# A change to a kernel

A Trainium2 kernel in Tile for eight cores. Each change is traced through the code before it is run; then its result is given, and at the end why.

## The inputs

From the reference program:

~~~python
kernel_name = 'mk_macaron_d1_jaxref_r4_257eb4'
_drawn_inputs = setup_float32
def setup_float32(seed: int=0):
    np.random.seed(seed)
    _w = jnp.asarray
    def _L0_attn_setup():
        import jax, jax.numpy as jnp
        import numpy as np
        MASK_VAL = -1000000000.0
        D_MODEL = 256
        N_HEADS = 16
        key = jax.random.key(0)
        ks = jax.random.split(key, 7)
        b, n, d = (2, 512, D_MODEL)
        def xavier(k, shape):
            fan_in, fan_out = (shape[1], shape[0])
            lim = float(np.sqrt(6.0 / (fan_in + fan_out)))
            return jax.random.uniform(k, shape, jnp.float32, -lim, lim)
        return {'x': jax.random.normal(ks[0], (b, n, d), jnp.float32), 'Wq': xavier(ks[1], (d, d)), 'bq': jnp.zeros((d,), jnp.float32), 'Wkv': xavier(ks[2], (2 * d, d)), 'bkv': jnp.zeros((2 * d,), jnp.float32), 'Wo': xavier(ks[3], (d, d)), 'bo': jnp.zeros((d,), jnp.float32)}
    _L0_attn_in = _L0_attn_setup()
    def _L0_ffn_setup():
        import jax, jax.numpy as jnp
        import numpy as np
        CAPACITY_FACTOR = 1.25
        key = jax.random.key(0)
        ks = jax.random.split(key, 6)
        B, S, H, E = (4, 1024, 256, 8)
        scale = 1.0 / np.sqrt(H)
        return {'tokens': jax.random.normal(ks[0], (B, S, H), dtype=jnp.float32), 'gate_w': jax.random.normal(ks[1], (E, H), dtype=jnp.float32) * scale, 'w1': jax.random.normal(ks[2], (E, H, H), dtype=jnp.float32) * scale, 'b1': jax.random.normal(ks[3], (E, H), dtype=jnp.float32) * 0.01, 'w2': jax.random.normal(ks[4], (E, H, H), dtype=jnp.float32) * scale, 'b2': jax.random.normal(ks[5], (E, H), dtype=jnp.float32) * 0.01}
    _L0_ffn_in = _L0_ffn_setup()
    _d = {'L0_attn_x': _L0_attn_in['x'], 'L0_attn_Wq': _L0_attn_in['Wq'], 'L0_attn_bq': _L0_attn_in['bq'], 'L0_attn_Wkv': _L0_attn_in['Wkv'], 'L0_attn_bkv': _L0_attn_in['bkv'], 'L0_attn_Wo': _L0_attn_in['Wo'], 'L0_attn_bo': _L0_attn_in['bo'], 'L0_ffn_gate_w': _L0_ffn_in['gate_w'], 'L0_ffn_w1': _L0_ffn_in['w1'], 'L0_ffn_b1': _L0_ffn_in['b1'], 'L0_ffn_w2': _L0_ffn_in['w2'], 'L0_ffn_b2': _L0_ffn_in['b2']}
    _x0 = _d['L0_attn_x']
    _d['L0_attn_x'] = jax.random.normal(jax.random.fold_in(jax.random.key(0), 1), (8, 1024, 256), dtype=_x0.dtype)
    del _x0
    return _d
def setup_float32(seed=0):
    import zlib
    import numpy as np
    out = dict(_drawn_inputs(seed))
    spreads = {'L0_attn_bq': (0.0, 0.8), 'L0_attn_bkv': (0.0, 0.1), 'L0_attn_bo': (0.0, 0.1)}
    factors = {}
    for name, (base, spread) in spreads.items():
        noise = np.random.default_rng([zlib.crc32(name.encode()), seed]).standard_normal(out[name].shape)
        drawn = base * np.exp(spread * noise) if base else spread * noise
        out[name] = jnp.asarray(drawn.astype(out[name].dtype))
    for name, factor in factors.items():
        out[name] = (out[name] * factor).astype(out[name].dtype)
    return out
def setup_inputs():
    return {k: jnp.asarray(v).astype(jnp.bfloat16) for k, v in setup_float32(0).items()}
~~~

## The kernel

This version passes the check below.

~~~python
from concourse import mybir, bass
from concourse.masks import make_identity
BF = mybir.dt.bfloat16
F32 = mybir.dt.float32
I32 = mybir.dt.int32
AF = mybir.ActivationFunctionType
ALU = mybir.AluOpType
AX = mybir.AxisListType
RANKS = [list(range(8))]
EPS = 1e-5
CAP = 1280.0
def input_shard_spec():
    return {"L0_attn_x": (("core_a", "core_b", "hbm"), None, None)}
class K:
    pass
def load_all(k):
    nc, c = k.nc, k.const
    ins = k.ins
    x = ins["L0_attn_x"]
    k.xs = [c.tile([128, 2, 256], BF, name=f"xs{u}") for u in range(4)]
    k.wq = c.tile([128, 2, 256], BF, name="wq")
    k.wkv = c.tile([128, 4, 256], BF, name="wkv")
    k.wo = c.tile([128, 2, 256], BF, name="wo")
    k.gate = c.tile([8, 256], BF, name="gate")
    k.brow = c.tile([1, 4, 256], BF, name="brow")
    warm = c.tile([1, 2], F32, name="warm")
    nc.gpsimd.memset(warm[:], 0.0)
    def ldx(u, eng):
        eng.dma_start(out=k.xs[u][:], in_=x[0, 256 * u:256 * u + 256, :].rearrange("(t p) d -> p t d", p=128))
    wkv = ins["L0_attn_Wkv"][:, :].rearrange("(o p) i -> p o i", p=128)
    ldx(0, nc.sync)
    nc.scalar.dma_start(out=k.wq[:], in_=ins["L0_attn_Wq"][:, :].rearrange("(o p) i -> p o i", p=128))
    nc.sync.dma_start(out=k.wkv[:, 0:2], in_=wkv[:, 0:2])
    nc.scalar.dma_start(out=k.brow[:, 0, :], in_=ins["L0_attn_bq"][None, :])
    nc.scalar.dma_start(out=k.brow[:, 1:3, :], in_=ins["L0_attn_bkv"][None, :].rearrange("a (t d) -> a t d", t=2))
    nc.scalar.activation(warm[:], warm[:], AF.Exp)
    ldx(1, nc.sync)
    nc.sync.dma_start(out=k.wkv[:, 2:4], in_=wkv[:, 2:4])
    nc.sync.dma_start(out=k.gate[:], in_=ins["L0_ffn_gate_w"][:, :])
    nc.sync.dma_start(out=k.wo[:], in_=ins["L0_attn_Wo"][:, :].rearrange("(o p) i -> p o i", p=128))
    nc.sync.dma_start(out=k.brow[:, 3, :], in_=ins["L0_attn_bo"][None, :])
    ldx(2, nc.sync)
    ldx(3, nc.sync)
def constants(k):
    nc, c = k.nc, k.const
    k.ident = c.tile([128, 128], BF, name="ident")
    make_identity(nc, k.ident[:])
    k.ones = c.tile([128, 128], BF, name="ones")
    nc.vector.memset(k.ones[:], 1.0)
    k.mhalf = c.tile([128, 2], F32, name="mhalf")
    nc.vector.memset(k.mhalf[:], -0.5)
    k.wqT = c.tile([128, 2, 16, 32], BF, name="wqT")
    k.wkT = c.tile([128, 2, 16, 32], BF, name="wkT")
    nc.vector.memset(k.wqT[:], 0.0)
    nc.vector.memset(k.wkT[:], 0.0)
    k.pad = c.tile([1, 2, 16, 32], BF, name="pad")
    nc.gpsimd.memset(k.pad[:], 0.0)
    nc.gpsimd.memset(k.pad[:, 1, :, 16:17], 1.0)
    k.mask = c.tile([128, 192], BF, name="mask")
    nc.gpsimd.memset(k.mask[:], 1.0)
    for (p0, c0) in ((0, 0), (64, 0), (64, 64), (0, 128)):
        nc.gpsimd.affine_select(out=k.mask[p0:p0 + 64, c0:c0 + 64], in_=k.mask[p0:p0 + 64, c0:c0 + 64],
                                compare_op=ALU.is_ge, fill=0.0, base=0, pattern=[[1, 64]], channel_multiplier=-1)
    k.zer = c.tile([1, 512], BF, name="zer")
    nc.vector.memset(k.zer[:], 0.0)
    k.wvT = c.tile([128, 2, 256], BF, name="wvT")
    k.woT = c.tile([128, 2, 264], BF, name="woT")
    k.wgl = c.tile([128, 2, 8], BF, name="wgl")
    k.cm1 = c.tile([128, 8], F32, name="cm1")
    k.cm2 = c.tile([128, 8], F32, name="cm2")
    nc.vector.memset(k.cm1[:], 0.0)
    nc.vector.memset(k.cm2[:], 0.0)
    k.l1s = c.tile([128, 8, 8], F32, name="l1s")
    k.rstd = c.tile([128, 8], F32, name="rstd")
    k.v, k.vr, k.vz = [], [], []
def make_v(k):
    nc, c = k.nc, k.const
    u = len(k.v)
    v = c.tile([128, 2, 16, 17], BF, name=f"v{u}")
    vr = c.tile([128, 16, 17], BF, name=f"vr{u}")
    vz = c.tile([128, 2, 16, 17], BF, name=f"vz{u}")
    nc.gpsimd.memset(v[:, :, :, 16], 1.0)
    nc.gpsimd.memset(vr[:, :, 16], 1.0)
    nc.gpsimd.memset(vz[64:128, 0], 0.0)
    nc.gpsimd.memset(vz[0:64, 1], 0.0)
    k.v.append(v)
    k.vr.append(vr)
    k.vz.append(vz)
def psA(k, shape=(128, 512), dtype=F32):
    return k.pA.tile(list(shape), dtype, name="A", tag="A")
def psS(k, shape=(128, 2, 512), dtype=F32):
    return k.pS.tile(list(shape), dtype, name="S", tag="S")
def weights_qk(k):
    nc = k.nc
    ps = psS(k, (128, 2, 1024), BF)
    for i, src in enumerate((k.wq, k.wkv)):
        for db in range(2):
            for ob in range(2):
                nc.tensor.transpose(ps[:, i, db * 256 + ob * 128: db * 256 + ob * 128 + 128],
                                    src[:, ob, db * 128:db * 128 + 128], k.ident[:])
        nc.scalar.copy((k.wqT, k.wkT)[i][:, :, :, 0:16], ps[:, i, 0:512].rearrange("p (d h j) -> p d h j", d=2, h=16))
    nc.gpsimd.tensor_copy(k.pad[:, :, :, 0:16], k.brow[:, 0:2, :].rearrange("a t (h j) -> a t h j", h=16))
    pb = psA(k)
    for i in range(2):
        for g in range(4):
            nc.tensor.matmul(pb[:, i * 4 + g:i * 4 + g + 1], k.pad[:, i, 4 * g:4 * g + 4, :].rearrange("a h j -> a (h j)"),
                             k.ones[0:1, 0:1], start=True, stop=True)
    k.bqk = k.const.tile([128, 8], F32, name="bqk")
    nc.scalar.copy(k.bqk[:], pb[:, 0:8])
def weights_v(k):
    nc = k.nc
    ps = psA(k, (128, 1024), BF)
    for db in range(2):
        for ob in range(2):
            nc.tensor.transpose(ps[:, db * 256 + ob * 128: db * 256 + ob * 128 + 128],
                                k.wkv[:, 2 + ob, db * 128:db * 128 + 128], k.ident[:])
    nc.vector.tensor_copy(k.wvT[:], ps[:, 0:512].rearrange("p (d o) -> p d o", d=2))
def weights_rest(k):
    nc, c = k.nc, k.const
    gf = c.tile([8, 256], F32, name="gf")
    gm = c.tile([8, 1], F32, name="gm")
    nc.vector.tensor_reduce(out=gm[:], in_=k.gate[:], op=ALU.add, axis=AX.X)
    nc.vector.tensor_scalar(out=gm[:], in0=gm[:], scalar1=1.0 / 256.0, scalar2=None, op0=ALU.mult)
    nc.vector.tensor_scalar(out=gf[:], in0=k.gate[:], scalar1=gm[:, 0:1], scalar2=None, op0=ALU.subtract)
    ghl = c.tile([8, 2, 256], BF, name="ghl")
    nc.vector.tensor_copy(ghl[:, 0, :], gf[:])
    nc.vector.tensor_sub(ghl[:, 1, :], gf[:], ghl[:, 0, :])
    pg = psA(k, (128, 1024), BF)
    for i in range(2):
        for db in range(2):
            nc.tensor.transpose(pg[:, (i * 2 + db) * 8:(i * 2 + db) * 8 + 8], ghl[:, i, db * 128:db * 128 + 128], k.ident[0:8, 0:8])
    k.gT = c.tile([128, 2, 2, 8], BF, name="gT")
    nc.vector.tensor_copy(k.gT[:].rearrange("p a b e -> p (a b e)"), pg[:, 0:32])
def weights_out(k):
    nc, c = k.nc, k.const
    ps = psA(k, (128, 1024), BF)
    for fb in range(2):
        for ob in range(2):
            nc.tensor.transpose(ps[:, fb * 256 + ob * 128: fb * 256 + ob * 128 + 128],
                                k.wo[:, ob, fb * 128:fb * 128 + 128], k.ident[:])
    nc.vector.tensor_copy(k.woT[:, :, 0:256], ps[:, 0:512].rearrange("p (f o) -> p f o", f=2))
    pw = psA(k)
    for fb in range(2):
        n = 0
        for ob in range(2):
            for i in range(2):
                nc.tensor.matmul(pw[:, fb * 8:fb * 8 + 8], k.wo[:, ob, fb * 128:fb * 128 + 128], k.gT[:, i, ob, :],
                                 start=(n == 0), stop=(n == 3))
                n += 1
    for i in range(2):
        for b in range(2):
            nc.tensor.matmul(pw[:, 16 + i * 2 + b:17 + i * 2 + b], k.brow[:, 2 + i, b * 128:b * 128 + 128], k.ones[0:1, 0:1],
                             start=True, stop=True)
    wgf = c.tile([128, 2, 8], F32, name="wgf")
    bcol = c.tile([128, 4], BF, name="bcol")
    nc.vector.tensor_copy(wgf[:].rearrange("p a e -> p (a e)"), pw[:, 0:16])
    nc.vector.tensor_copy(bcol[:], pw[:, 16:20])
    nc.vector.tensor_copy(k.woT[:, :, 256:264], wgf[:])
    nc.vector.tensor_sub(k.wgl[:], wgf[:], k.woT[:, :, 256:264])
    pc = psA(k)
    nc.tensor.matmul(pc[0:1, 0:256], k.ones[0:1, 0:1], k.brow[:, 3, :], start=True, stop=False)
    nc.tensor.matmul(pc[0:1, 256:264], bcol[:, 2:3], k.gT[:, 0, 0, :], start=False, stop=False)
    nc.tensor.matmul(pc[0:1, 256:264], bcol[:, 3:4], k.gT[:, 0, 1, :], start=False, stop=False)
    nc.tensor.matmul(pc[0:1, 256:264], bcol[:, 2:3], k.gT[:, 1, 0, :], start=False, stop=False)
    nc.tensor.matmul(pc[0:1, 256:264], bcol[:, 3:4], k.gT[:, 1, 1, :], start=False, stop=False)
    for fb in range(2):
        nc.tensor.matmul(pc[0:1, 256:264], bcol[:, fb:fb + 1], k.wgl[:, fb, :], start=False, stop=False)
        nc.tensor.matmul(pc[0:1, 0:264], bcol[:, fb:fb + 1], k.woT[:, fb, :], start=False, stop=(fb == 1))
    cf = c.tile([1, 264], F32, name="cf")
    k.crow = c.tile([1, 2, 264], BF, name="crow")
    nc.vector.tensor_copy(cf[:], pc[0:1, 0:264])
    nc.vector.tensor_copy(k.crow[:, 0, :], cf[:])
    nc.vector.tensor_sub(k.crow[:, 1, :], cf[:], k.crow[:, 0, :])
def ln_pair(k, u, ps_tile):
    nc, w = k.nc, k.work
    xs = k.xs[u]
    mv = w.tile([128, 2, 2], F32, name="mv")
    ve = w.tile([128, 2], F32, name="ve")
    for t in range(2):
        st = w.tile([128, 6], F32, name="st")
        nc.vector.bn_stats(out=st[:], in_=xs[:, t, :])
        nc.vector.bn_aggr(out=mv[:, t, :], in_=st[:])
    nc.vector.tensor_scalar(out=ve[:], in0=mv[:, :, 1], scalar1=EPS, scalar2=None, op0=ALU.add)
    rstd = k.rstd[:, 2 * u:2 * u + 2]
    nc.gpsimd.tensor_tensor(out=rstd, in0=ve[:], in1=k.mhalf[:], op=ALU.pow)
    xn = w.tile([128, 2, 256], BF, name="xn")
    for t in range(2):
        nc.vector.tensor_scalar(out=xn[:, t, :], in0=xs[:, t, :], scalar1=mv[:, t, 0:1], scalar2=k.rstd[:, 2 * u + t:2 * u + t + 1],
                                op0=ALU.subtract, op1=ALU.mult)
    std = k.const.tile([128, 2], F32, name=f"std{u}")
    nc.vector.tensor_mul(std[:], ve[:], rstd)
    for t in range(2):
        for db in range(2):
            nc.tensor.transpose(ps_tile[:, db * 256 + t * 128:db * 256 + t * 128 + 128], xn[:, t, db * 128:db * 128 + 128], k.ident[:])
    xT = k.const.tile([128, 2, 256], BF, name=f"xT{u}")
    nc.vector.tensor_copy(xT[:], ps_tile[:, 0:512].rearrange("p (d n) -> p d n", d=2))
    return xT, std
def qk_proj(k, u, xT, wT, bcol, name, get, act=False):
    nc = k.nc
    dst = k.const.tile([128, 4, 256], BF, name=f"{name}{u}")
    for half in range(2):
        ps = get(half)
        for gi in range(2):
            g = half * 2 + gi
            for db in range(2):
                nc.tensor.matmul(ps[:, gi * 256:gi * 256 + 256], wT[:, db, 4 * g:4 * g + 4, :].rearrange("p h j -> p (h j)"),
                                 xT[:, db, :], start=(db == 0), stop=(db == 1))
            if act:
                nc.scalar.activation(dst[:, g, :], ps[:, gi * 256:gi * 256 + 256], AF.Identity, bias=k.bqk[:, bcol + g:bcol + g + 1])
        if not act:
            nc.vector.tensor_tensor(out=dst[:, 2 * half:2 * half + 2, :], in0=ps[:, 0:512].rearrange("p (g n) -> p g n", g=2),
                                    in1=k.bqk[:, bcol + 2 * half:bcol + 2 * half + 2].unsqueeze(2).to_broadcast([128, 2, 256]), op=ALU.add)
    return dst
def v_proj(k, u, xT):
    nc = k.nc
    make_v(k)
    v, vr, vz = k.v[u], k.vr[u], k.vz[u]
    ps = psA(k)
    for t in range(2):
        for db in range(2):
            nc.tensor.matmul(ps[:, t * 256:t * 256 + 256], xT[:, db, t * 128:t * 128 + 128], k.wvT[:, db, :],
                             start=(db == 0), stop=(db == 1))
    nc.vector.tensor_copy(v[:, :, :, 0:16], ps[:, 0:512].rearrange("p (t h j) -> p t h j", t=2, h=16))
    ps = psA(k)
    for half in range(2):
        src = 128 + 64 * (1 - half)
        for db in range(2):
            nc.tensor.matmul(ps[64 * half:64 * half + 64, 0:256], xT[:, db, src:src + 64], k.wvT[:, db, :],
                             start=(db == 0), stop=(db == 1))
    nc.vector.tensor_copy(vr[:, :, 0:16], ps[:, 0:256].rearrange("p (h j) -> p h j", h=16))
    nc.gpsimd.tensor_copy(vz[0:64, 0], v[0:64, 0])
    nc.gpsimd.tensor_copy(vz[64:128, 1], vr[64:128])
def gate1(k, u, xT, std, ps):
    nc, w = k.nc, k.work
    for t in range(2):
        n = 0
        for db in range(2):
            for i in range(2):
                nc.tensor.matmul(ps[:, 8 * t:8 * t + 8], xT[:, db, t * 128:t * 128 + 128], k.gT[:, i, db, :],
                                 start=(n == 0), stop=(n == 3))
                n += 1
    lg = w.tile([128, 2, 8], F32, name="lg")
    nc.vector.tensor_copy(lg[:].rearrange("p t e -> p (t e)"), ps[:, 0:16])
    for t in range(2):
        m8 = w.tile([128, 8], F32, name="m8")
        nc.vector.max(out=m8[:], in_=lg[:, t, :])
        nc.vector.scalar_tensor_tensor(out=k.cm1[:], in0=lg[:, t, :], scalar=m8[:, 1:2], in1=k.cm1[:], op0=ALU.is_ge, op1=ALU.add)
        nc.vector.tensor_scalar(out=k.l1s[:, 2 * u + t, :], in0=lg[:, t, :], scalar1=std[:, t:t + 1], scalar2=None, op0=ALU.mult)
def project_x(k, u):
    px = psA(k, (128, 1024), BF)
    k.xT.append(ln_pair(k, u, px))
def project_qk(k, u):
    xT = k.xT[u][0]
    if u == 0:
        sq, sk = psS(k), psS(k)
        k.qT.append(qk_proj(k, u, xT, k.wqT, 0, "qT", lambda h: sq[:, h, :]))
        k.kT.append(qk_proj(k, u, xT, k.wkT, 4, "kT", lambda h: sk[:, h, :], act=True))
    else:
        k.qT.append(qk_proj(k, u, xT, k.wqT, 0, "qT", lambda h: psA(k)))
        k.kT.append(qk_proj(k, u, xT, k.wkT, 4, "kT", lambda h: psA(k)))
def project_v(k, u):
    v_proj(k, u, k.xT[u][0])
def project_g(k, u):
    xT, std = k.xT[u]
    gate1(k, u, xT, std, psA(k))
def full_banks(t):
    per_r = []
    for r in range(4):
        blocks = [(4 * g + r, kt) for g in range(4) for kt in range(t)]
        per_r.append([blocks[i:i + 4] for i in range(0, len(blocks), 4)])
    return [("full", t, per_r[r][i]) for i in range(t) for r in range(4)]
def diag_banks(u):
    return [("diag", u, (8 * gg + r, 8 * gg + 4 + r)) for gg in range(2) for r in range(4)]
def emit_scores(k, kind, banks):
    nc = k.nc
    S = psS(k)
    todo = [[] for _ in banks]
    for b, (_, idx, blocks) in enumerate(banks):
        if kind == "full":
            t = idx
            for c, (h, kt) in enumerate(blocks):
                g, r = h // 4, h % 4
                todo[b].append((S[:, b, c * 128:c * 128 + 128],
                                k.kT[kt // 2][32 * r:32 * r + 32, g, (kt % 2) * 128:(kt % 2) * 128 + 128],
                                k.qT[t // 2][32 * r:32 * r + 32, g, (t % 2) * 128:(t % 2) * 128 + 128]))
        else:
            u = idx
            for c, h in enumerate(blocks):
                g, r = h // 4, h % 4
                o = c * 192
                kT, qT = k.kT[u], k.qT[u]
                rr = slice(32 * r, 32 * r + 32)
                for (p0, co, kc, qc, n) in ((0, 0, 0, 0, 128), (64, 0, 128, 128, 64), (64, 64, 64, 64, 64),
                                            (0, 128, 192, 192, 64), (64, 128, 128, 192, 64)):
                    todo[b].append((S[p0:p0 + 64, b, o + co:o + co + n], kT[rr, g, kc:kc + 64], qT[rr, g, qc:qc + n]))
    for i in range(max(len(x) for x in todo)):
        for x in todo:
            if i < len(x):
                nc.tensor.matmul(x[i][0], x[i][1], x[i][2], start=True, stop=True)
    nb = len(banks)
    width = 512 if kind == "full" else 384
    P = k.pp.tile([128, 2, 512], BF, name="P", tag="P")
    nc.scalar.activation(P[:, 0:nb, 0:width], S[:, 0:nb, 0:width], AF.Exp, scale=0.25)
    if kind == "diag":
        pv = P[:, 0:nb, 0:384].rearrange("p b (c n) -> p b c n", c=2)
        nc.vector.tensor_tensor(out=pv, in0=pv, in1=k.mask[:].unsqueeze(1).unsqueeze(1).to_broadcast([128, nb, 2, 192]), op=ALU.mult)
    return P
def get_acc(k, t):
    if t not in k.acc:
        a = psA(k)
        k.acc[t] = a
        k.nc.tensor.matmul(a[:, 0:272], k.zer[:, 0:128], k.zer[:, 0:272], start=True, stop=False, skip_group_check=True)
    return k.acc[t]
def emit_pv(k, kind, banks, P):
    nc = k.nc
    for b, (_, idx, blocks) in enumerate(banks):
        if kind == "full":
            acc = get_acc(k, idx)
            for c, (h, kt) in enumerate(blocks):
                nc.tensor.matmul(acc[:, 17 * h:17 * h + 17], P[:, b, c * 128:c * 128 + 128], k.v[kt // 2][:, kt % 2, h, :],
                                 start=False, stop=False, skip_group_check=True)
        else:
            u = idx
            a0, a1 = get_acc(k, 2 * u), get_acc(k, 2 * u + 1)
            for c, h in enumerate(blocks):
                o = c * 192
                hs = slice(17 * h, 17 * h + 17)
                nc.tensor.matmul(a0[0:64, hs], P[:, b, o:o + 64], k.vz[u][:, 0, h, :], start=False, stop=False, skip_group_check=True)
                nc.tensor.matmul(a1[0:64, hs], P[:, b, o:o + 64], k.vz[u][:, 1, h, :], start=False, stop=False, skip_group_check=True)
                nc.tensor.matmul(a0[64:128, hs], P[:, b, o + 64:o + 128], k.v[u][:, 0, h, :], start=False, stop=False, skip_group_check=True)
                nc.tensor.matmul(a1[64:128, hs], P[:, b, o + 128:o + 192], k.vr[u][:, h, :], start=False, stop=False, skip_group_check=True)
def finish_tile(k, t):
    nc, w = k.nc, k.work
    acc = k.acc.pop(t)
    av = acc[:, 0:272].rearrange("p (h j) -> p h j", h=16)
    rs = w.tile([128, 16], F32, name="rs")
    nc.vector.reciprocal(rs[:], av[:, :, 16])
    on = w.tile([128, 16, 16], BF, name="on")
    nc.vector.tensor_tensor(out=on[:], in0=av[:, :, 0:16], in1=rs[:].unsqueeze(2).to_broadcast([128, 16, 16]), op=ALU.mult)
    pt = psA(k, (128, 1024), BF)
    of = on[:].rearrange("p h j -> p (h j)")
    for fb in range(2):
        nc.tensor.transpose(pt[:, fb * 128:fb * 128 + 128], of[:, fb * 128:fb * 128 + 128], k.ident[:])
    oT = w.tile([128, 2, 128], BF, name="oT")
    nc.vector.tensor_copy(oT[:].rearrange("p a n -> p (a n)"), pt[:, 0:256])
    pj = psA(k)
    nc.tensor.matmul(pj[:, 0:264], k.ones[0:1, :], k.crow[:, 0, :], start=True, stop=False)
    nc.tensor.matmul(pj[:, 0:264], k.ones[0:1, :], k.crow[:, 1, :], start=False, stop=False)
    for fb in range(2):
        nc.tensor.matmul(pj[:, 256:264], oT[:, fb, :], k.wgl[:, fb, :], start=False, stop=False, skip_group_check=True)
    for fb in range(2):
        nc.tensor.matmul(pj[:, 0:264], oT[:, fb, :], k.woT[:, fb, :], start=False, stop=(fb == 1))
    xo = k.const.tile([128, 256], BF, name=f"xo{t}")
    nc.vector.tensor_tensor(out=xo[:], in0=pj[:, 0:256], in1=k.xs[t // 2][:, t % 2, :], op=ALU.add)
    lg = w.tile([128, 8], F32, name="lg2")
    nc.vector.tensor_tensor(out=lg[:], in0=pj[:, 256:264], in1=k.l1s[:, t, :], op=ALU.add)
    m8 = w.tile([128, 8], F32, name="m8")
    nc.vector.max(out=m8[:], in_=lg[:])
    nc.vector.scalar_tensor_tensor(out=k.cm2[:], in0=lg[:], scalar=m8[:, 1:2], in1=k.cm2[:], op0=ALU.is_ge, op1=ALU.add)
    ball = k.ball[t]
    cc = k.cc
    inc = cc.remote_dma_broadcast_einops(ball[:], xo[:], remote_sem=cc.sems[t], repeat="R p f -> S p R f")
    cc.wait_inc(cc.sems[t], inc, acquire=[ball[:]])
    nc.sync.dma_start(out=k.out[:, t * 128:t * 128 + 128, :].rearrange("r p d -> p r d"), in_=ball[:])
def attention(k):
    seq = []
    for u in range(4):
        seq.append(("full", full_banks(2 * u)))
        seq.append(("diag", diag_banks(u)))
        seq.append(("full", full_banks(2 * u + 1)))
    runs = []
    for kind, banks in seq:
        if runs and kind == "full" and runs[-1][0] == "full":
            runs[-1][1].extend(banks)
        else:
            runs.append([kind, list(banks)])
    sets = []
    for kind, banks in runs:
        for i in range(0, len(banks), 2):
            sets.append((kind, banks[i:i + 2]))
    last_of, first_q = {}, {}
    for i, (kind, banks) in enumerate(sets):
        for b in banks:
            for t in ((b[1],) if kind == "full" else (2 * b[1], 2 * b[1] + 1)):
                last_of[t] = i
                first_q.setdefault(t // 2, i)
    hooks = {}
    def at(i, f):
        hooks.setdefault(i, []).append(f)
    at(0, lambda: weights_v(k))
    at(0, lambda: project_x(k, 1))
    at(0, lambda: project_qk(k, 1))
    at(0, lambda: project_v(k, 0))
    at(3, lambda: weights_rest(k))
    at(3, lambda: project_g(k, 0))
    at(3, lambda: weights_out(k))
    at(5, lambda: project_v(k, 1))
    at(6, lambda: project_g(k, 1))
    for u in (2, 3):
        n = first_q[u]
        at(n - 10, lambda u=u: project_x(k, u))
        at(n - 8, lambda u=u: project_qk(k, u))
        at(n - 3, lambda u=u: project_v(k, u))
        at(n - 1, lambda u=u: project_g(k, u))
    pend = []
    def drain_one():
        i, kind, banks, P = pend.pop(0)
        emit_pv(k, kind, banks, P)
        for t in sorted(last_of):
            if last_of[t] == i:
                finish_tile(k, t)
    for i, (kind, banks) in enumerate(sets):
        P = emit_scores(k, kind, banks)
        pend.append((i, kind, banks, P))
        for f in hooks.get(i, ()):
            f()
        while len(pend) > (5 if i < 6 else 3):
            drain_one()
    while pend:
        drain_one()
def kernel(tc, ins, outs):
    nc = tc.nc
    k = K()
    k.nc, k.tc, k.ins, k.out = nc, tc, ins, outs[0]
    k.qT, k.kT, k.acc, k.xT = [], [], {}, []
    with tc.sbuf_pool(name="const", bufs=1) as k.const, tc.sbuf_pool(name="work", bufs=3) as k.work, \
            tc.sbuf_pool(name="pp", bufs=16) as k.pp, \
            tc.psum_pool(name="pS", bufs=3) as k.pS, tc.psum_pool(name="pA", bufs=2) as k.pA:
        load_all(k)
        constants(k)
        k.ball = [k.const.tile([128, 8, 256], BF, name=f"ball{t}") for t in range(8)]
        with tc.collective(replica_groups=RANKS, shared_outs=[b[:] for b in k.ball], sems=8) as k.cc:
            project_x(k, 0)
            weights_qk(k)
            project_qk(k, 0)
            attention(k)
~~~

## The check

Each version is built for the chip and then run in the instruction-level simulator with its race detector on. The run must end, and the outputs must be finite and agree with the reference within bounds. A version can fail by a data race, a semaphore race, a deadlock, NaN or inf, wrong values, a read of memory that it has not written, or a refusal by the build. The simulator fills memory that was never written with NaN and refuses most reads of bytes that still belong to an earlier tile. Tile gives a tile its slot at its first write; tiles of one tag take their slots in the order in which the code first writes them, while other ready work may be reordered; a deadlock over slots is found when the kernel is built.

## Change 1, to the kernel above

~~~diff
--- before.py
+++ after.py
@@ -13,20 +13,23 @@
     return {"L0_attn_x": (("core_a", "core_b", "hbm"), None, None)}
 class K:
     pass
+CHUNKS = [[0], [1], [2, 3], [4, 5], [6, 7]]
+CH = {t: (c, i) for c, ts in enumerate(CHUNKS) for i, t in enumerate(ts)}
 def load_all(k):
     nc, c = k.nc, k.const
     ins = k.ins
     x = ins["L0_attn_x"]
-    k.xs = [c.tile([128, 2, 256], BF, name=f"xs{u}") for u in range(4)]
+    k.xs = [c.tile([128, len(ts), 256], BF, name=f"xs{i}") for i, ts in enumerate(CHUNKS)]
     k.wq = c.tile([128, 2, 256], BF, name="wq")
     k.wkv = c.tile([128, 4, 256], BF, name="wkv")
     k.wo = c.tile([128, 2, 256], BF, name="wo")
     k.gate = c.tile([8, 256], BF, name="gate")
     k.brow = c.tile([1, 4, 256], BF, name="brow")
     warm = c.tile([1, 2], F32, name="warm")
-    nc.gpsimd.memset(warm[:], 0.0)
-    def ldx(u, eng):
-        eng.dma_start(out=k.xs[u][:], in_=x[0, 256 * u:256 * u + 256, :].rearrange("(t p) d -> p t d", p=128))
+    nc.vector.memset(warm[:], 0.0)
+    def ldx(i, eng):
+        a, b = 128 * CHUNKS[i][0], 128 * CHUNKS[i][-1] + 128
+        eng.dma_start(out=k.xs[i][:], in_=x[0, a:b, :].rearrange("(t p) d -> p t d", p=128))
     wkv = ins["L0_attn_Wkv"][:, :].rearrange("(o p) i -> p o i", p=128)
     ldx(0, nc.sync)
     nc.scalar.dma_start(out=k.wq[:], in_=ins["L0_attn_Wq"][:, :].rearrange("(o p) i -> p o i", p=128))
@@ -35,12 +38,13 @@
     nc.scalar.dma_start(out=k.brow[:, 1:3, :], in_=ins["L0_attn_bkv"][None, :].rearrange("a (t d) -> a t d", t=2))
     nc.scalar.activation(warm[:], warm[:], AF.Exp)
     ldx(1, nc.sync)
+    ldx(2, nc.sync)
     nc.sync.dma_start(out=k.wkv[:, 2:4], in_=wkv[:, 2:4])
     nc.sync.dma_start(out=k.gate[:], in_=ins["L0_ffn_gate_w"][:, :])
     nc.sync.dma_start(out=k.wo[:], in_=ins["L0_attn_Wo"][:, :].rearrange("(o p) i -> p o i", p=128))
     nc.sync.dma_start(out=k.brow[:, 3, :], in_=ins["L0_attn_bo"][None, :])
-    ldx(2, nc.sync)
     ldx(3, nc.sync)
+    ldx(4, nc.sync)
 def constants(k):
     nc, c = k.nc, k.const
     k.ident = c.tile([128, 128], BF, name="ident")
@@ -72,20 +76,6 @@
     nc.vector.memset(k.cm2[:], 0.0)
     k.l1s = c.tile([128, 8, 8], F32, name="l1s")
     k.rstd = c.tile([128, 8], F32, name="rstd")
-    k.v, k.vr, k.vz = [], [], []
-def make_v(k):
-    nc, c = k.nc, k.const
-    u = len(k.v)
-    v = c.tile([128, 2, 16, 17], BF, name=f"v{u}")
-    vr = c.tile([128, 16, 17], BF, name=f"vr{u}")
-    vz = c.tile([128, 2, 16, 17], BF, name=f"vz{u}")
-    nc.gpsimd.memset(v[:, :, :, 16], 1.0)
-    nc.gpsimd.memset(vr[:, :, 16], 1.0)
-    nc.gpsimd.memset(vz[64:128, 0], 0.0)
-    nc.gpsimd.memset(vz[0:64, 1], 0.0)
-    k.v.append(v)
-    k.vr.append(vr)
-    k.vz.append(vz)
 def psA(k, shape=(128, 512), dtype=F32):
     return k.pA.tile(list(shape), dtype, name="A", tag="A")
 def psS(k, shape=(128, 2, 512), dtype=F32):
@@ -171,128 +161,145 @@
     nc.vector.tensor_copy(cf[:], pc[0:1, 0:264])
     nc.vector.tensor_copy(k.crow[:, 0, :], cf[:])
     nc.vector.tensor_sub(k.crow[:, 1, :], cf[:], k.crow[:, 0, :])
-def ln_pair(k, u, ps_tile):
+def ln_stats(k, c):
     nc, w = k.nc, k.work
-    xs = k.xs[u]
-    mv = w.tile([128, 2, 2], F32, name="mv")
-    ve = w.tile([128, 2], F32, name="ve")
-    for t in range(2):
+    n = len(CHUNKS[c])
+    xs = k.xs[c]
+    t0 = CHUNKS[c][0]
+    mv = k.const.tile([128, n, 2], F32, name=f"mv{c}")
+    ve = k.const.tile([128, n], F32, name=f"ve{c}")
+    for t in range(n):
         st = w.tile([128, 6], F32, name="st")
         nc.vector.bn_stats(out=st[:], in_=xs[:, t, :])
         nc.vector.bn_aggr(out=mv[:, t, :], in_=st[:])
     nc.vector.tensor_scalar(out=ve[:], in0=mv[:, :, 1], scalar1=EPS, scalar2=None, op0=ALU.add)
-    rstd = k.rstd[:, 2 * u:2 * u + 2]
-    nc.gpsimd.tensor_tensor(out=rstd, in0=ve[:], in1=k.mhalf[:], op=ALU.pow)
-    xn = w.tile([128, 2, 256], BF, name="xn")
-    for t in range(2):
-        nc.vector.tensor_scalar(out=xn[:, t, :], in0=xs[:, t, :], scalar1=mv[:, t, 0:1], scalar2=k.rstd[:, 2 * u + t:2 * u + t + 1],
+    rstd = k.rstd[:, t0:t0 + n]
+    nc.gpsimd.tensor_tensor(out=rstd, in0=ve[:], in1=k.mhalf[:, 0:n], op=ALU.pow)
+    xn = k.const.tile([128, n, 256], BF, name=f"xn{c}")
+    for t in range(n):
+        nc.vector.tensor_scalar(out=xn[:, t, :], in0=xs[:, t, :], scalar1=mv[:, t, 0:1], scalar2=k.rstd[:, t0 + t:t0 + t + 1],
                                 op0=ALU.subtract, op1=ALU.mult)
-    std = k.const.tile([128, 2], F32, name=f"std{u}")
-    nc.vector.tensor_mul(std[:], ve[:], rstd)
-    for t in range(2):
-        for db in range(2):
-            nc.tensor.transpose(ps_tile[:, db * 256 + t * 128:db * 256 + t * 128 + 128], xn[:, t, db * 128:db * 128 + 128], k.ident[:])
-    xT = k.const.tile([128, 2, 256], BF, name=f"xT{u}")
-    nc.vector.tensor_copy(xT[:], ps_tile[:, 0:512].rearrange("p (d n) -> p d n", d=2))
-    return xT, std
-def qk_proj(k, u, xT, wT, bcol, name, get, act=False):
-    nc = k.nc
-    dst = k.const.tile([128, 4, 256], BF, name=f"{name}{u}")
-    for half in range(2):
-        ps = get(half)
-        for gi in range(2):
-            g = half * 2 + gi
-            for db in range(2):
-                nc.tensor.matmul(ps[:, gi * 256:gi * 256 + 256], wT[:, db, 4 * g:4 * g + 4, :].rearrange("p h j -> p (h j)"),
-                                 xT[:, db, :], start=(db == 0), stop=(db == 1))
-            if act:
-                nc.scalar.activation(dst[:, g, :], ps[:, gi * 256:gi * 256 + 256], AF.Identity, bias=k.bqk[:, bcol + g:bcol + g + 1])
-        if not act:
-            nc.vector.tensor_tensor(out=dst[:, 2 * half:2 * half + 2, :], in0=ps[:, 0:512].rearrange("p (g n) -> p g n", g=2),
-                                    in1=k.bqk[:, bcol + 2 * half:bcol + 2 * half + 2].unsqueeze(2).to_broadcast([128, 2, 256]), op=ALU.add)
-    return dst
-def v_proj(k, u, xT):
-    nc = k.nc
-    make_v(k)
-    v, vr, vz = k.v[u], k.vr[u], k.vz[u]
+    k.xn[c], k.ve[c] = xn, ve
+def xn_transpose(k, c, px):
+    nc = k.nc
+    n = len(CHUNKS[c])
+    xn = k.xn[c]
+    for t in range(n):
+        for db in range(2):
+            nc.tensor.transpose(px[:, db * 128 * n + t * 128:db * 128 * n + t * 128 + 128], xn[:, t, db * 128:db * 128 + 128], k.ident[:])
+    xT = k.const.tile([128, 2, 128 * n], BF, name=f"xT{c}")
+    nc.vector.tensor_copy(xT[:], px[:, 0:256 * n].rearrange("p (d n) -> p d n", d=2))
+    k.xT[c] = xT
+def qk_part(k, c, which, ps, g0, ng, act=False):
+    nc = k.nc
+    m = 128 * len(CHUNKS[c])
+    store, wT, name = ((k.qT, k.wqT, "qT"), (k.kT, k.wkT, "kT"))[which]
+    if c not in store:
+        store[c] = k.const.tile([128, 4, m], BF, name=f"{name}{c}")
+    dst = store[c]
+    for gi in range(ng):
+        g = g0 + gi
+        for db in range(2):
+            nc.tensor.matmul(ps[:, gi * m:gi * m + m], wT[:, db, 4 * g:4 * g + 4, :].rearrange("p h j -> p (h j)"),
+                             k.xT[c][:, db, :], start=(db == 0), stop=(db == 1))
+        if act:
+            nc.scalar.activation(dst[:, g, :], ps[:, gi * m:gi * m + m], AF.Identity, bias=k.bqk[:, 4 * which + g:4 * which + g + 1])
+    if not act:
+        b = 4 * which + g0
+        nc.vector.tensor_tensor(out=dst[:, g0:g0 + ng, :], in0=ps[:, 0:ng * m].rearrange("p (g n) -> p g n", g=ng),
+                                in1=k.bqk[:, b:b + ng].unsqueeze(2).to_broadcast([128, ng, m]), op=ALU.add)
+def v_proj(k, c):
+    nc, cp = k.nc, k.const
+    n = len(CHUNKS[c])
+    xT = k.xT[c]
+    v = cp.tile([128, n, 8, 2, 17], BF, name=f"v{c}")
+    vr = cp.tile([128, n, 8, 17], BF, name=f"vr{c}")
+    vz = cp.tile([128, n, 8, 2, 17], BF, name=f"vz{c}")
+    k.v[c], k.vr[c], k.vz[c] = v, vr, vz
+    nc.gpsimd.memset(v[:, :, :, :, 16], 1.0)
+    nc.gpsimd.memset(vr[:, :, :, 16], 1.0)
+    nc.gpsimd.memset(vz[64:128, :, :, 0, :], 0.0)
+    nc.gpsimd.memset(vz[0:64, :, :, 1, :], 0.0)
     ps = psA(k)
-    for t in range(2):
+    for t in range(n):
         for db in range(2):
             nc.tensor.matmul(ps[:, t * 256:t * 256 + 256], xT[:, db, t * 128:t * 128 + 128], k.wvT[:, db, :],
                              start=(db == 0), stop=(db == 1))
-    nc.vector.tensor_copy(v[:, :, :, 0:16], ps[:, 0:512].rearrange("p (t h j) -> p t h j", t=2, h=16))
+    for t in range(n):
+        nc.vector.tensor_copy(v[:, t, :, :, 0:16], ps[:, t * 256:t * 256 + 256].rearrange("p (s q j) -> p q s j", s=2, q=8))
+def vr_proj(k, c):
+    nc = k.nc
+    n = len(CHUNKS[c])
+    xT = k.xT[c]
+    v, vr, vz = k.v[c], k.vr[c], k.vz[c]
     ps = psA(k)
-    for half in range(2):
-        src = 128 + 64 * (1 - half)
-        for db in range(2):
-            nc.tensor.matmul(ps[64 * half:64 * half + 64, 0:256], xT[:, db, src:src + 64], k.wvT[:, db, :],
-                             start=(db == 0), stop=(db == 1))
-    nc.vector.tensor_copy(vr[:, :, 0:16], ps[:, 0:256].rearrange("p (h j) -> p h j", h=16))
-    nc.gpsimd.tensor_copy(vz[0:64, 0], v[0:64, 0])
-    nc.gpsimd.tensor_copy(vz[64:128, 1], vr[64:128])
-def gate1(k, u, xT, std, ps):
+    for t in range(n):
+        for half in range(2):
+            src = t * 128 + 64 * (1 - half)
+            for db in range(2):
+                nc.tensor.matmul(ps[64 * half:64 * half + 64, t * 128:t * 128 + 128], xT[:, db, src:src + 64], k.wvT[:, db, 128:256],
+                                 start=(db == 0), stop=(db == 1))
+    nc.vector.tensor_copy(vr[:, :, :, 0:16], ps[:, 0:n * 128].rearrange("p (t q j) -> p t q j", t=n, q=8))
+    nc.gpsimd.tensor_copy(vz[0:64, :, :, 0, :], v[0:64, :, :, 0, :])
+    nc.gpsimd.tensor_copy(vz[64:128, :, :, 1, :], vr[64:128])
+def gate1(k, c):
     nc, w = k.nc, k.work
-    for t in range(2):
-        n = 0
+    xT = k.xT[c]
+    ps = psA(k)
+    ts = CHUNKS[c]
+    std = w.tile([128, 2], F32, name="std")
+    nc.vector.tensor_mul(std[:, 0:len(ts)], k.ve[c][:], k.rstd[:, ts[0]:ts[-1] + 1])
+    for t in range(len(ts)):
+        m = 0
         for db in range(2):
             for i in range(2):
                 nc.tensor.matmul(ps[:, 8 * t:8 * t + 8], xT[:, db, t * 128:t * 128 + 128], k.gT[:, i, db, :],
-                                 start=(n == 0), stop=(n == 3))
-                n += 1
+                                 start=(m == 0), stop=(m == 3))
+                m += 1
     lg = w.tile([128, 2, 8], F32, name="lg")
-    nc.vector.tensor_copy(lg[:].rearrange("p t e -> p (t e)"), ps[:, 0:16])
-    for t in range(2):
+    nc.vector.tensor_copy(lg[:, 0:len(ts)].rearrange("p t e -> p (t e)"), ps[:, 0:8 * len(ts)])
+    for t in range(len(ts)):
         m8 = w.tile([128, 8], F32, name="m8")
         nc.vector.max(out=m8[:], in_=lg[:, t, :])
         nc.vector.scalar_tensor_tensor(out=k.cm1[:], in0=lg[:, t, :], scalar=m8[:, 1:2], in1=k.cm1[:], op0=ALU.is_ge, op1=ALU.add)
-        nc.vector.tensor_scalar(out=k.l1s[:, 2 * u + t, :], in0=lg[:, t, :], scalar1=std[:, t:t + 1], scalar2=None, op0=ALU.mult)
-def project_x(k, u):
-    px = psA(k, (128, 1024), BF)
-    k.xT.append(ln_pair(k, u, px))
-def project_qk(k, u):
-    xT = k.xT[u][0]
-    if u == 0:
-        sq, sk = psS(k), psS(k)
-        k.qT.append(qk_proj(k, u, xT, k.wqT, 0, "qT", lambda h: sq[:, h, :]))
-        k.kT.append(qk_proj(k, u, xT, k.wkT, 4, "kT", lambda h: sk[:, h, :], act=True))
-    else:
-        k.qT.append(qk_proj(k, u, xT, k.wqT, 0, "qT", lambda h: psA(k)))
-        k.kT.append(qk_proj(k, u, xT, k.wkT, 4, "kT", lambda h: psA(k)))
-def project_v(k, u):
-    v_proj(k, u, k.xT[u][0])
-def project_g(k, u):
-    xT, std = k.xT[u]
-    gate1(k, u, xT, std, psA(k))
+        nc.vector.tensor_scalar(out=k.l1s[:, ts[t], :], in0=lg[:, t, :], scalar1=std[:, t:t + 1], scalar2=None, op0=ALU.mult)
+def qT_of(k, t, h):
+    g, r = h // 4, h % 4
+    c, i = CH[t]
+    return k.qT[c][32 * r:32 * r + 32, g, 128 * i:128 * i + 128]
+def kT_of(k, t, h):
+    g, r = h // 4, h % 4
+    c, i = CH[t]
+    return k.kT[c][32 * r:32 * r + 32, g, 128 * i:128 * i + 128]
 def full_banks(t):
     per_r = []
     for r in range(4):
         blocks = [(4 * g + r, kt) for g in range(4) for kt in range(t)]
         per_r.append([blocks[i:i + 4] for i in range(0, len(blocks), 4)])
     return [("full", t, per_r[r][i]) for i in range(t) for r in range(4)]
-def diag_banks(u):
-    return [("diag", u, (8 * gg + r, 8 * gg + 4 + r)) for gg in range(2) for r in range(4)]
-def emit_scores(k, kind, banks):
+def diag_banks(t):
+    return [("diag", t, (r, 4 + r)) for r in range(4)]
+def make_sets():
+    sets = []
+    for t in range(8):
+        for banks in (full_banks(t), diag_banks(t)):
+            for i in range(0, len(banks), 2):
+                sets.append((t, banks[0][0], banks[i:i + 2]))
+    return sets
+def emit_scores(k, t, kind, banks):
     nc = k.nc
     S = psS(k)
     todo = [[] for _ in banks]
-    for b, (_, idx, blocks) in enumerate(banks):
+    for b, (_, _, blocks) in enumerate(banks):
         if kind == "full":
-            t = idx
             for c, (h, kt) in enumerate(blocks):
-                g, r = h // 4, h % 4
-                todo[b].append((S[:, b, c * 128:c * 128 + 128],
-                                k.kT[kt // 2][32 * r:32 * r + 32, g, (kt % 2) * 128:(kt % 2) * 128 + 128],
-                                k.qT[t // 2][32 * r:32 * r + 32, g, (t % 2) * 128:(t % 2) * 128 + 128]))
+                todo[b].append((S[:, b, c * 128:c * 128 + 128], kT_of(k, kt, h), qT_of(k, t, h)))
         else:
-            u = idx
-            for c, h in enumerate(blocks):
-                g, r = h // 4, h % 4
+            for c, q in enumerate(blocks):
                 o = c * 192
-                kT, qT = k.kT[u], k.qT[u]
-                rr = slice(32 * r, 32 * r + 32)
-                for (p0, co, kc, qc, n) in ((0, 0, 0, 0, 128), (64, 0, 128, 128, 64), (64, 64, 64, 64, 64),
-                                            (0, 128, 192, 192, 64), (64, 128, 128, 192, 64)):
-                    todo[b].append((S[p0:p0 + 64, b, o + co:o + co + n], kT[rr, g, kc:kc + 64], qT[rr, g, qc:qc + n]))
+                for (p0, co, h, kc, qc, n) in ((0, 0, q, 0, 0, 128), (64, 64, q, 64, 64, 64), (64, 0, q + 8, 0, 0, 64),
+                                               (0, 128, q + 8, 64, 64, 64), (64, 128, q + 8, 0, 64, 64)):
+                    todo[b].append((S[p0:p0 + 64, b, o + co:o + co + n], kT_of(k, t, h)[:, kc:kc + 64], qT_of(k, t, h)[:, qc:qc + n]))
     for i in range(max(len(x) for x in todo)):
         for x in todo:
             if i < len(x):
@@ -311,38 +318,46 @@
         k.acc[t] = a
         k.nc.tensor.matmul(a[:, 0:272], k.zer[:, 0:128], k.zer[:, 0:272], start=True, stop=False, skip_group_check=True)
     return k.acc[t]
-def emit_pv(k, kind, banks, P):
-    nc = k.nc
-    for b, (_, idx, blocks) in enumerate(banks):
+def emit_pv(k, t, kind, banks, P):
+    nc = k.nc
+    acc = get_acc(k, t)
+    def mm(out, lhsT, rhs):
+        nc.tensor.matmul(out, lhsT, rhs, start=False, stop=False, skip_group_check=True)
+    for b, (_, _, blocks) in enumerate(banks):
         if kind == "full":
-            acc = get_acc(k, idx)
             for c, (h, kt) in enumerate(blocks):
-                nc.tensor.matmul(acc[:, 17 * h:17 * h + 17], P[:, b, c * 128:c * 128 + 128], k.v[kt // 2][:, kt % 2, h, :],
-                                 start=False, stop=False, skip_group_check=True)
+                cc, i = CH[kt]
+                o = 34 * (h % 8) + 17 * (h // 8)
+                mm(acc[:, o:o + 17], P[:, b, c * 128:c * 128 + 128], k.v[cc][:, i, h % 8, h // 8, :])
         else:
-            u = idx
-            a0, a1 = get_acc(k, 2 * u), get_acc(k, 2 * u + 1)
-            for c, h in enumerate(blocks):
+            cc, i = CH[t]
+            for c, q in enumerate(blocks):
                 o = c * 192
-                hs = slice(17 * h, 17 * h + 17)
-                nc.tensor.matmul(a0[0:64, hs], P[:, b, o:o + 64], k.vz[u][:, 0, h, :], start=False, stop=False, skip_group_check=True)
-                nc.tensor.matmul(a1[0:64, hs], P[:, b, o:o + 64], k.vz[u][:, 1, h, :], start=False, stop=False, skip_group_check=True)
-                nc.tensor.matmul(a0[64:128, hs], P[:, b, o + 64:o + 128], k.v[u][:, 0, h, :], start=False, stop=False, skip_group_check=True)
-                nc.tensor.matmul(a1[64:128, hs], P[:, b, o + 128:o + 192], k.vr[u][:, h, :], start=False, stop=False, skip_group_check=True)
-def finish_tile(k, t):
+                mm(acc[0:64, 34 * q:34 * q + 34], P[:, b, o:o + 64], k.vz[cc][:, i, q].rearrange("p s j -> p (s j)"))
+                mm(acc[64:128, 34 * q:34 * q + 17], P[:, b, o + 64:o + 128], k.v[cc][:, i, q, 0, :])
+                mm(acc[64:128, 34 * q + 17:34 * q + 34], P[:, b, o + 128:o + 192], k.vr[cc][:, i, q, :])
+def finish_norm(k, t):
     nc, w = k.nc, k.work
     acc = k.acc.pop(t)
-    av = acc[:, 0:272].rearrange("p (h j) -> p h j", h=16)
-    rs = w.tile([128, 16], F32, name="rs")
-    nc.vector.reciprocal(rs[:], av[:, :, 16])
-    on = w.tile([128, 16, 16], BF, name="on")
-    nc.vector.tensor_tensor(out=on[:], in0=av[:, :, 0:16], in1=rs[:].unsqueeze(2).to_broadcast([128, 16, 16]), op=ALU.mult)
+    av = acc[:, 0:272].rearrange("p (q s j) -> p q s j", q=8, s=2)
+    rs = w.tile([128, 8, 2], F32, name="rs")
+    nc.vector.reciprocal(rs[:], av[:, :, :, 16])
+    on = w.tile([128, 2, 8, 16], BF, name="on")
+    nc.vector.tensor_tensor(out=on[:].rearrange("p s q j -> p q s j"), in0=av[:, :, :, 0:16],
+                            in1=rs[:].unsqueeze(3).to_broadcast([128, 8, 2, 16]), op=ALU.mult)
+    k.on[t] = on
+def finish_T(k, t):
+    nc, w = k.nc, k.work
+    of = k.on.pop(t)
     pt = psA(k, (128, 1024), BF)
-    of = on[:].rearrange("p h j -> p (h j)")
-    for fb in range(2):
-        nc.tensor.transpose(pt[:, fb * 128:fb * 128 + 128], of[:, fb * 128:fb * 128 + 128], k.ident[:])
+    for fb in range(2):
+        nc.tensor.transpose(pt[:, fb * 128:fb * 128 + 128], of[:, fb].rearrange("p q j -> p (q j)"), k.ident[:])
     oT = w.tile([128, 2, 128], BF, name="oT")
     nc.vector.tensor_copy(oT[:].rearrange("p a n -> p (a n)"), pt[:, 0:256])
+    k.oT[t] = oT
+def finish_out(k, t):
+    nc, w = k.nc, k.work
+    oT = k.oT.pop(t)
     pj = psA(k)
     nc.tensor.matmul(pj[:, 0:264], k.ones[0:1, :], k.crow[:, 0, :], start=True, stop=False)
     nc.tensor.matmul(pj[:, 0:264], k.ones[0:1, :], k.crow[:, 1, :], start=False, stop=False)
@@ -350,8 +365,9 @@
         nc.tensor.matmul(pj[:, 256:264], oT[:, fb, :], k.wgl[:, fb, :], start=False, stop=False, skip_group_check=True)
     for fb in range(2):
         nc.tensor.matmul(pj[:, 0:264], oT[:, fb, :], k.woT[:, fb, :], start=False, stop=(fb == 1))
+    c, i = CH[t]
     xo = k.const.tile([128, 256], BF, name=f"xo{t}")
-    nc.vector.tensor_tensor(out=xo[:], in0=pj[:, 0:256], in1=k.xs[t // 2][:, t % 2, :], op=ALU.add)
+    nc.vector.tensor_tensor(out=xo[:], in0=pj[:, 0:256], in1=k.xs[c][:, i, :], op=ALU.add)
     lg = w.tile([128, 8], F32, name="lg2")
     nc.vector.tensor_tensor(out=lg[:], in0=pj[:, 256:264], in1=k.l1s[:, t, :], op=ALU.add)
     m8 = w.tile([128, 8], F32, name="m8")
@@ -363,74 +379,81 @@
     cc.wait_inc(cc.sems[t], inc, acquire=[ball[:]])
     nc.sync.dma_start(out=k.out[:, t * 128:t * 128 + 128, :].rearrange("r p d -> p r d"), in_=ball[:])
 def attention(k):
-    seq = []
-    for u in range(4):
-        seq.append(("full", full_banks(2 * u)))
-        seq.append(("diag", diag_banks(u)))
-        seq.append(("full", full_banks(2 * u + 1)))
-    runs = []
-    for kind, banks in seq:
-        if runs and kind == "full" and runs[-1][0] == "full":
-            runs[-1][1].extend(banks)
-        else:
-            runs.append([kind, list(banks)])
-    sets = []
-    for kind, banks in runs:
-        for i in range(0, len(banks), 2):
-            sets.append((kind, banks[i:i + 2]))
-    last_of, first_q = {}, {}
-    for i, (kind, banks) in enumerate(sets):
-        for b in banks:
-            for t in ((b[1],) if kind == "full" else (2 * b[1], 2 * b[1] + 1)):
-                last_of[t] = i
-                first_q.setdefault(t // 2, i)
-    hooks = {}
-    def at(i, f):
-        hooks.setdefault(i, []).append(f)
-    at(0, lambda: weights_v(k))
-    at(0, lambda: project_x(k, 1))
-    at(0, lambda: project_qk(k, 1))
-    at(0, lambda: project_v(k, 0))
-    at(3, lambda: weights_rest(k))
-    at(3, lambda: project_g(k, 0))
-    at(3, lambda: weights_out(k))
-    at(5, lambda: project_v(k, 1))
-    at(6, lambda: project_g(k, 1))
-    for u in (2, 3):
-        n = first_q[u]
-        at(n - 10, lambda u=u: project_x(k, u))
-        at(n - 8, lambda u=u: project_qk(k, u))
-        at(n - 3, lambda u=u: project_v(k, u))
-        at(n - 1, lambda u=u: project_g(k, u))
-    pend = []
-    def drain_one():
-        i, kind, banks, P = pend.pop(0)
-        emit_pv(k, kind, banks, P)
-        for t in sorted(last_of):
-            if last_of[t] == i:
-                finish_tile(k, t)
-    for i, (kind, banks) in enumerate(sets):
-        P = emit_scores(k, kind, banks)
-        pend.append((i, kind, banks, P))
-        for f in hooks.get(i, ()):
+    sets = make_sets()
+    jobs = {}
+    def at(i, f, *a, **kw):
+        jobs.setdefault(i, []).append(lambda: f(*a, **kw))
+    def tr(c):
+        xn_transpose(k, c, psA(k, (128, 1024), BF))
+    def qk(c, which, half):
+        qk_part(k, c, which, psA(k), 2 * half, 2)
+    at(0, ln_stats, k, 2)
+    at(0, weights_v, k)
+    at(0, v_proj, k, 0)
+    at(0, vr_proj, k, 0)
+    at(1, tr, 2)
+    at(1, v_proj, k, 1)
+    at(2, qk, 2, 0, 0)
+    at(2, vr_proj, k, 1)
+    at(3, qk, 2, 0, 1)
+    at(4, qk, 2, 1, 0)
+    at(5, qk, 2, 1, 1)
+    at(5, weights_rest, k)
+    at(6, weights_out, k)
+    at(7, v_proj, k, 2)
+    at(8, vr_proj, k, 2)
+    at(6, gate1, k, 0)
+    at(9, gate1, k, 1)
+    at(11, gate1, k, 2)
+    for c, n in ((3, 20), (4, 42)):
+        at(n - 10, ln_stats, k, c)
+        at(n - 7, tr, c)
+        at(n - 6, qk, c, 0, 0)
+        at(n - 4, qk, c, 0, 1)
+        at(n - 1, qk, c, 1, 0)
+        at(n + 1, qk, c, 1, 1)
+        at(n + 3, v_proj, k, c)
+        at(n + 4, vr_proj, k, c)
+        at(n + 6, gate1, k, c)
+    LAG = 3
+    for t in range(8):
+        end = (t + 1) * (t + 2) - 1 + LAG
+        at(end, finish_norm, k, t)
+        at(end + 2, finish_T, k, t)
+        at(end + 3, finish_out, k, t)
+    pend = {}
+    i = 0
+    while i < len(sets) or any(j >= i for j in jobs):
+        if i < len(sets):
+            pend[i] = emit_scores(k, *sets[i])
+        if i - LAG in pend:
+            emit_pv(k, *sets[i - LAG], pend.pop(i - LAG))
+        for f in jobs.get(i, ()):
             f()
-        while len(pend) > (5 if i < 6 else 3):
-            drain_one()
-    while pend:
-        drain_one()
+        i += 1
 def kernel(tc, ins, outs):
     nc = tc.nc
     k = K()
     k.nc, k.tc, k.ins, k.out = nc, tc, ins, outs[0]
-    k.qT, k.kT, k.acc, k.xT = [], [], {}, []
+    k.qT, k.kT, k.acc, k.xT, k.xn, k.ve, k.v, k.vr, k.vz, k.on, k.oT = [{} for _ in range(11)]
+    ET = mybir.EngineType
     with tc.sbuf_pool(name="const", bufs=1) as k.const, tc.sbuf_pool(name="work", bufs=3) as k.work, \
-            tc.sbuf_pool(name="pp", bufs=16) as k.pp, \
+            tc.sbuf_pool(name="pp", bufs=8) as k.pp, \
             tc.psum_pool(name="pS", bufs=3) as k.pS, tc.psum_pool(name="pA", bufs=2) as k.pA:
         load_all(k)
         constants(k)
         k.ball = [k.const.tile([128, 8, 256], BF, name=f"ball{t}") for t in range(8)]
-        with tc.collective(replica_groups=RANKS, shared_outs=[b[:] for b in k.ball], sems=8) as k.cc:
-            project_x(k, 0)
+        with tc.collective(replica_groups=RANKS, shared_outs=[b[:] for b in k.ball], sems=8) as k.cc, \
+                tc.manual_schedule(engines={ET.PE, ET.Activation}):
+            ln_stats(k, 0)
             weights_qk(k)
-            project_qk(k, 0)
+            xn_transpose(k, 0, psA(k, (128, 1024), BF))
+            s0 = psS(k)
+            qk_part(k, 0, 0, s0[:, 0, :], 0, 4)
+            qk_part(k, 0, 1, s0[:, 1, :], 0, 4, act=True)
+            ln_stats(k, 1)
+            xn_transpose(k, 1, psA(k, (128, 1024), BF))
+            s1 = psS(k)
+            qk_part(k, 1, 0, s1[:, 0, :], 0, 4)
+            qk_part(k, 1, 1, s1[:, 1, :], 0, 4)
             attention(k)
~~~

### Trace

1. Hunks in order.
   - `CHUNKS`/`CH`: x tiles become five, of 1, 1, 2, 2, 2 row blocks. `ldx` is re-indexed, and `warm` is memset on Vector.
   - `constants`: the `k.v` lists and `make_v` go.
   - `ln_pair` splits into `ln_stats` and `xn_transpose`. `qk_part`, `v_proj`, `vr_proj` and `gate1` work per chunk. `v`, `vz` become [128, n, 8, 2, 17] and `vr` [128, n, 8, 17].
   - Diagonals are per block, pairing head q with q+8. The accumulator column is 34*(h%8)+17*(h//8).
   - `finish_tile` becomes three functions. `attention` runs a step-indexed job table with LAG 3.
   - `kernel`: dicts, `pp` bufs 16 to 8, and `tc.manual_schedule` over PE and Activation.

2. Loads and names. Chunk 2 gives a=256, b=512, shape [128,2,256]; chunk 0 gives a=0, b=128, t=1. All five are loaded. The tuple names qT, kT, acc, xT, xn, ve, v, vr, vz, on, oT, which is 11, matching `range(11)`. `warm` has a Vector writer before its Exp. These agree.

3. `ln_stats`: for n=1, `mv[:, :, 1]` is [128,1], `mhalf[:, 0:n]` is [128,1], and `rstd[:, t0:t0+n]` covers its own columns. The pow on GpSimd has SBUF operands only. `xn{c}`, `ve{c}`, `mv{c}` are distinct const names, so they survive until the later transposes and `gate1`. In `xn_transpose` block (db, t) lands at db*128n + t*128, and the copy splits 256n into d=2. The layout is consistent.

4. `qk_part`. For c=0, m=128 and ng=4: 512 fp32 columns, one bank of `s0`. For c=2, m=256 and ng=2: 512 columns again. Does a later `start=True` destroy an earlier group in the bank? Each group's two matmuls finish before the next begins, and the flag clears bits, not data (the Trainium skill, PSUM page). The bias column 4*which+g0 equals the old 0 and 4. On the Activation path, ACT reads group g while PE's next group targets the same bank; Tile serializes same-bank pairs of two engines.

5. Diagonal scores. `diag_banks(t)` gives (r, 4+r), r=0..3; q covers 0..7 and q+8 the rest. For o=0:
   - rows 0-63, columns 0-127: head q, keys 0-63, queries 0-127;
   - rows 64-127, columns 64-127: head q, keys 64-127, queries 64-127;
   - rows 64-127, columns 0-63: head q+8, keys 0-63, queries 0-63;
   - rows 0-63, columns 128-191: head q+8, keys 64-127, queries 64-127;
   - rows 64-127, columns 128-191: head q+8, keys 0-63, queries 64-127.

   All 128 x 192 are written, so Exp reads no hole. The mask is triangular at (0,0), (64,0), (64,64), (0,128) and one at (0,64) and (64,128): exactly the causal need of these five blocks.

6. Could two row tiles write one bank together, which the PSUM page calls a collision? The row tile is h%4. In a diagonal bank q=r, 4+r, r+8, r+12 all have h%4=r; a full bank uses heads 4g+r. The set's other bank has another r but is a different bank of S. No bank mixes row tiles.

7. PV. `v_proj` copies `(s q j) -> p q s j`, so v[.., q, s] is head 8s+q. `vr_proj` uses weight columns 128:256, heads 8-15: rows 0-63 hold keys 64-127, rows 64-127 keys 0-63. `vz` s=0 has head q on rows 0-63 and zeros below; s=1 has zeros above and head q+8, keys 0-63, on rows 64-127.
   - acc[0:64] with P columns 0-63 and 34 columns of `vz`: both heads, queries 0-63, keys 0-63. Correct.
   - acc[64:128], first 17: `v` s=0 against head q, keys 0-127. Correct.
   - second 17: `vr` order matches P columns 128-191. Correct.

   Column 16 is 1.0 in `v` and `vr`, copied into `vz`; all of `vz` is covered by two memsets and two copies. The zero matmul covers columns 0:272 with `start=True`, so later ones accumulate.

8. `finish_norm` views acc as (q s j) and writes `on` as s, q, j, i.e. head order, so `of[:, fb]` is features 128*fb onward. Operands are three free dimensions with a single PSUM input; the `pv` multiply already has three. The two inputs start at partition 0. Legal.

9. Job order. Block t has 2t+2 sets and ends at (t+1)(t+2)-1.
   - t=0: sets 0-1, PV at steps 3-4, norm at 4, T at 6, out at 7. `weights_rest` at 5, `weights_out` and `gate1(0)` at 6, the latter appended before `finish_T`. `crow`, `woT`, `l1s` precede the out.
   - t=1: sets 2-5 use q and k made before `attention`; first PV at 5, `vr_proj(1)` at 2; out at 11, gate at 9.
   - t=2: sets 6-11; qT at steps 2-3, kT at 4-5, before diagonals 10-11; v and vr at 7-8, PV of them from 13.
   - t=4: sets 20-29; ln at 10, tr 13, qT at 14 and 16; kT at 19 and 21, diagonal at 28; v at 23-24, PV from 31.
   - t=6: sets 42-55; qT 36, 38; kT 41, 43, diagonal at 54; v 45-46; gate 48.
   - t=7: end=74, out at 77. The loop condition keeps running beyond 72 sets until jobs end, and `i - LAG in pend` drains set 71 at 74.

   Every producer precedes its reader.

10. Can fixed PE order deadlock on the two `A` slots? In program order, at most one accumulator and one temporary may be live. At step 3, acc(0) is written, then `qk` takes the other slot. At step 4 norm is acc(0)'s last read; at 5 acc(1) is written, then qk and `pg` in turn. At 6 `ps`, `pw`, `pc`: each is copied out before the next is first written. At 8, PV, `vr_proj`'s temporary, then norm(1); acc(2) starts at 9. acc(t+1) always comes at end+1. At no point are more than two `A` tiles live, so the issue order itself is a feasible execution.

11. `S`: weights, `s0`, `s1` fill three slots; set 0 takes the first after two ACT copies issued earlier. Each later S is consumed by its own Exp. Banks: 3*2+2=8. `P`: four live at most with LAG 3, against 8. `on` lives two steps, `oT` one, against 3. `std`, `lg` for one-block chunks are read only in their written columns. SBUF falls by 16 KiB in `pp`; const growth is a few KiB.

12. Semaphores: `finish_out` keeps `cc.sems[t]` one per t, `wait_inc` before the sync output DMA, `xo{t}` and `ball{t}` unique. How `tc.manual_schedule` is implemented is not printed; its two engines' order is shown feasible by steps 9-11.

13. Weighing. No fault was found. The riskiest new access is the 34-column `vz` product into acc[0:64]; it is closed by the `vr_proj` line `src = t * 128 + 64 * (1 - half)` and the two zero memsets. Second is PE order against two `A` slots, closed by norm at `end` before the next accumulator at `end + 1`. The residual risk is the unseen scheduling builder. The forecast is a pass.

Verdict before the run: it passes the check (chance of passing: 85 in 100).

### Result

The version passed the check.

## Why change 1 passed

A near version read memory that it had not written, or went out of bounds:

~~~text
concourse.bass_interp.WorkerFailure: Worker process crashed during simulation: 1 (exit code 1), 2 (exit code 1), 3 (exit code 1), 4 (exit code 1), 5 (exit code 1), 6 (exit code 1), 7 (exit code 1), 8 (exit code 1)
Worker 1 raised RuntimeError: Attempt to read data for sbuf tensor l1s_166 (id: 30) accessed memory that's uninitialized
(The other workers' errors are in this exception's `raised`, and on stderr.)
~~~

From that version to this one:

~~~diff
--- before.py
+++ after.py
@@ -403,5 +403,5 @@
     at(7, v_proj, k, 2)
     at(8, vr_proj, k, 2)
-    at(9, gate1, k, 0)
+    at(6, gate1, k, 0)
     at(9, gate1, k, 1)
     at(11, gate1, k, 2)
~~~

The place that could most easily have broken is `l1s`. `k.l1s` is a const tile with no memset; only `gate1` writes it, one column block per row block, and `finish_out` reads `k.l1s[:, t, :]`. Tile orders a read after writes already traced, so the write must be issued first.

For t=0, `end = (t + 1) * (t + 2) - 1 + LAG` is 1+3=4, so `at(end + 3, finish_out, k, t)` fires at step 7. `at(6, gate1, k, 0)` issues the write at step 6.

The near version had `at(9, gate1, k, 0)`: `finish_out` at 7 read block 0 two steps before its writer, and the simulator stopped with "sbuf tensor l1s_166 ... accessed memory that's uninitialized". That one line is the only difference.

The other blocks keep the order: gate 9 before out 11 (t=1), gate 11 before out 17 and 25 (t=2, 3), gate 26 before out 35 and 47, gate 48 before out 61 and 77. `gT`, which `gate1` reads, comes from `weights_rest` at 5, ahead of step 6. The rule comes from the code's issue order and the message.

On a chip. No chip run of this version is shown, and a pass in the simulator leaves that open.

The trace in hindsight. The forecast was right. Step 9 decided it: it put `gate1(0)` at 6 ahead of the out at 7 and named `l1s`, the exact read the near version failed on. Step 13, however, ranked the `vz` product as riskiest and left `l1s` out.

Step 11 is true in "SBUF falls by 16 KiB in `pp`": a P slot is 2*512*2 = 2048 bytes per partition, and 16 minus 8 slots give 16 KiB per partition. Its "const growth is a few KiB" was not added up there but holds: the `xn` tiles moved into `const` take 8*256*2 = 4096 bytes per partition, and `mv` and `ve` add little.

Step 12 rested on the unprinted `tc.manual_schedule`; the pass settles that doubt for the build and simulator, along with step 10's two `A` slots.

To carry over. When a monolithic finish routine is split into steps of a hand-written job table, compute for each tile without an initial fill the step of its writer and of its first reader, for the earliest block first.
